# A change to a kernel

A Trainium2 kernel in raw Bass. Each change is traced through the code before it is run; then its result is given, and at the end why.

## The inputs

The reference program's inputs, by name, type and shape:

~~~text
x: float32 [6250, 256]
src: int32 [206250]
dst: int32 [206250]
edge_attr_3: float32 [206250, 3]
L0_gnn_W: float32 [256, 256]
L0_gnn_a_src: float32 [8, 32]
L0_gnn_a_dst: float32 [8, 32]
L0_gnn_edge_W: float32 [256, 3]
L0_gnn_edge_b: float32 [256]
L0_gnn_bias: float32 [256]
L0_mix_Wqkv: float32 [768, 256]
L0_mix_bqkv: float32 [768]
L0_mix_Wproj: float32 [256, 256]
L0_mix_bproj: float32 [256]
L0_mix_temperature: float32 [1, 8, 1, 1]
L0_ffn_Wr: float32 [256, 8]
L0_ffn_br: float32 [8]
L0_ffn_W1: float32 [8, 256, 256]
L0_ffn_b1: float32 [8, 256]
L0_ffn_g1: float32 [8, 256]
L0_ffn_be1: float32 [8, 256]
L0_ffn_m1: float32 [8, 256]
L0_ffn_v1: float32 [8, 256]
L0_ffn_W2: float32 [8, 256, 256]
L0_ffn_b2: float32 [8, 256]
L0_ffn_g2: float32 [8, 256]
L0_ffn_be2: float32 [8, 256]
L0_ffn_m2: float32 [8, 256]
L0_ffn_v2: float32 [8, 256]
L0_ffn_Wo: float32 [8, 256, 256]
L0_ffn_bo: float32 [8, 256]
~~~

## The kernel

This version passes the check below. Parts that the changes do not touch are left out, as marked.

~~~python
import numpy as np
import concourse.bass as bass
import concourse.mybir as mybir
from contextlib import ExitStack
F32 = mybir.dt.float32
BF16 = mybir.dt.bfloat16
I32 = mybir.dt.int32
ALU = mybir.AluOpType
ACT = mybir.ActivationFunctionType
AX = mybir.AxisListType.X
P = 128
C = 256
H = 8
HD = C // H
# ... lines 15 to 25 left out
VE = HD + 1
SRC_W = H * VE
EF = 3
EP = 3 * EF
DST_W = C
HALF = C + P
TG = 2
GE = TG * P
WN = P // 2
KW = 8
PRE_OF = 4
BATCHES = 8
NEG = -1.0e36
def wait(eng, sem, value):
    if not (isinstance(value, int) and value <= 0):
        eng.wait_ge(sem, value)
def ready(eng, sem, k, u, inc=1):
    wait(eng, sem[u], inc * (k + 1))
def freed(eng, sem, k, u, inc=1):
    wait(eng, sem[u], inc * k)
def before(eng, sem, k, u, inc=1):
# ... lines 47 to 114 left out
class Kit:
    def __init__(self, nc, stack, tag=""):
        self.nc, self.stack, self.tag, self.sems = nc, stack, tag, []
    def sb(self, name, shape, dt=F32):
        return self.stack.enter_context(self.nc.sbuf_tensor(self.tag + name, shape, dt))
    def ps(self, name, shape, dt=F32):
        return self.stack.enter_context(self.nc.psum_tensor(self.tag + name, shape, dt))
    def sem(self, name):
        self.sems.append(self.nc.alloc_semaphore(self.tag + name))
        return self.sems[-1]
# ... lines 125 to 127 left out
    def sem2(self, name, slots=2):
        return [self.sem(f"{name}_{u}") for u in range(slots)]
def row(d, i):
    return d[bass.ds(i, 1)]
def stage_start(nc, dims, ins, keep, scr):
    NT, N, T, S, NJ, NW = (dims[n] for n in ("NT", "N", "T", "S", "NJ", "NW"))
    TB = -(-T // P)
    SB = BATCHES
    SP = S // SB
    SH = S // 2
    PW = 3 * GE + 2
# ... lines 139 to 145 stand in the diff
        s = Kit(nc, st, "p_")
        w_nat = s.sb("w_nat", [P, 2, C])
        a_blk = s.sb("a_blk", [P, 2, H])
        stats = s.sb("stats", [P, NT, 6])
        t0 = s.sb("t0", [P, NT])
        t1 = s.sb("t1", [P, NT])
# ... lines 152 to 186 left out
        edge_rel = s.sb("edge_rel", [P, SP, SB, TG])
        edge_idx = s.sb("edge_idx", [P, SP, SB, TG], I32)
        jrow_i = edge_idx[:].rearrange("p q b t -> p (q b t)")[0:1, 0:S]
        trow_i = edge_idx[:].rearrange("p q b t -> p (q b t)")[0:1, S:2 * S]
        fl = s.sb("fl", [NW, KS, 2])
# ... lines 192 to 200 stand in the diff
        ps_r = [s.ps(f"ps_r{u}", [P, TG, P]) for u in range(2)]
        ps_j = [ps_h[u][:, 0:SH] for u in range(2)]
        ps_e, ps_jc = ps_h[2][0:NJ, 0:1], ps_h[2][:, 8:8 + SB]
        ps_fold, ps_b = ps_h[2][:, 32:32 + 2 * H].rearrange("p (c h) -> p c h", c=2), ps_h[2][0:1, C:2 * C]
        x_in = [s.sem(f"x_in{b}") for b in range(NX)]
# ... lines 206 to 243 left out
        rel_put = s.sem("rel_put")
        idx_put = s.sem("idx_put")
        stored = s.sem("stored")
        xn_made = s.sem("xn_made")
        xt_done = s.sem("xt_done")
# ... lines 249 to 260 stand in the diff
            @block.sync
            def _(sp):
                sp.dma_start(last_i[:], ins["group_last"]).then_inc(l_in, 16)
                def load_x(b):
                    sp.dma_start(x_all[:, b * XB:(b + 1) * XB, :], ins["x"][:, b * XB:(b + 1) * XB, :]).then_inc(x_in[b], 16)
# ... lines 266 to 271 left out
                for c in range(2):
                    sp.dma_start(w_h[:, c, :, 1:VE], ins["w_t"][:, c, :].rearrange("p (h d) -> p h d", d=HD)).then_inc(wh_in, 16)
# ... lines 274 to 279 left out
                for b in range(3, NX):
                    load_x(b)
                for i in range(NT + LAG):
                    if i < NT:
                        sp.wait_ge(hs_made, i + 1)
# ... lines 285 to 295 stand in the diff
                            sp.dma_start(keep["b_rows"][part:part + 1, :], keep["b_parts"][:, part, :]).then_inc(b_laid, 16)
                    if 12 <= i < 36 and i % 2 == 0:
                        sp.wait_ge(w_made, 1)
                        m = (i - 12) // 2
                        if m < 3:
                            sp.dma_start(keep["w_rows"][m:m + 1, :], w_parts[EF:EF + 1, m, :]).then_inc(w_laid, 16)
                        else:
                            part, n = (m - 3) // 3, (m - 3) % 3
# ... lines 304 to 311 stand in the diff
            @block.gpsimd
            def _(pool):
                nc.gpsimd.iota(steps_i, pattern=[[1, S]], base=0, channel_multiplier=0).then_inc(iotas, 1)
                nc.gpsimd.iota(scol_i[:], pattern=[[1, SB]], base=0, channel_multiplier=SB).then_inc(iotas, 1)
                nc.gpsimd.iota(iota_i[:], pattern=[[1, P]], base=0, channel_multiplier=0).then_inc(iotas, 1)
# ... lines 317 to 329 left out
                for b in range(SB):
                    pool.wait_ge(rel_made, b + 1)
                    pool.indirect_dma_start(out=got[0:SP, b, 0:GE], out_offset=None, in_=ins["src_rows"], in_offset=at(b)).then_inc(src_in, 16)
# ... lines 333 to 347 left out
            def _(pe):
# ... lines 349 to 366 left out
                def turn(i):
                    pe.wait_ge(xn_made, i + 1)
                    wait(pe, xnT_made, i - RT + 1)
                    for c in range(2):
                        last = PE.transpose(ps_t[i % RT][:, c, :], xn[:, i % R, c * P:(c + 1) * P], ident[:])
                    last.then_inc(xt_done, 1)
                def turn_rows(b):
# ... lines 374 to 379 left out
                    for t in range(TG):
# ... lines 381 to 388 left out
                for i in range(NT):
# ... lines 390 to 392 left out
                    wait(pe, hs_made, i - RT + 1)
                    for c in range(2):
                        last = PE.matmul(ps_h[i % RT][:, 0:SRC_W], x_all[:, i, c * P:(c + 1) * P], keep["w_h"][:, c, :], start=(c == 0), stop=(c == 1))
# ... lines 396 to 400 left out
            @block.scalar
            def _(act):
                def root(b):
                    act.wait_ge(var_made, b + 1)
                    A.activation(t1[:, batch(b)], var[:, batch(b)], ACT.Sqrt, bias=eps[:, 0:1]).then_inc(std_made, 1)
# ... lines 406 to 419 stand in the diff
                put(1)
                for i in range(NT + 2):
                    u = i % R
                    if i >= XB and i % XB == 0 and i // XB + 1 < NX:
                        root(i // XB + 1)
                    if i + 2 < NT:
                        put(i + 2)
# ... lines 427 to 437 stand in the diff
                        A.activation(edge_rel[:, :, b, :].rearrange("p q t -> p t q"), ps_r[b % 2][:, :, 0:SP], ACT.Copy, scale=-1.0).then_inc(rel_put, 1)
            @block.vector
            def _(dve):
                n = [0]
                def link(ins_):
# ... lines 443 to 445 left out
                def measure(i):
                    if i % XB == 0:
                        dve.wait_ge(x_in[i // XB], 16)
                    V.bn_stats(stats[:, i, :], x_all[:, i, :]).then_inc(stats_made, 1)
                def variance(b):
                    q = batch(b)
                    dve.wait_ge(stats_made, (b + 1) * XB)
                    V.tensor_tensor(t0[:, q], stats[:, q, 1], stats[:, q, 4], ALU.subtract)
# ... lines 454 to 462 left out
                def normalise(i):
                    wait(dve, xt_done, i - R + 1)
                    V.tensor_scalar(xn[:, i % R, :], x_all[:, i, :], keep["rstd"][:, i:i + 1], keep["nmr"][:, i:i + 1],
# ... lines 466 to 478 left out
                link(V.tensor_scalar(thr[:], steps[:, 0:NJ], float(WN), float(WN), ALU.mult, ALU.add))
# ... lines 480 to 502 left out
                link(V.tensor_tensor(tcol[0:SP], scol[0:SP], jcol[0:SP], ALU.subtract))
# ... lines 504 to 506 left out
                link(V.tensor_scalar(j64[0:SP], jcol[0:SP], float(WN), None, ALU.mult))
                dve.wait_ge(folded, 1)
                dve.wait_ge(wh_in, 32)
                for c in range(2):
                    V.tensor_copy(w_h[:, c, :, 0], ps_fold[:, c, :])
                dve.wait_ge(bias_in, 16 * 4)
# ... lines 513 to 529 stand in the diff
                    V.tensor_scalar(trow_i, trow, float(T - 1), None, ALU.min).then_inc(rows_made, 1)
                    V.tensor_scalar(jrow_i, jrow, float(NJ - 1), None, ALU.min).then_inc(rows_made, 1)
                def scales():
                    link(V.tensor_scalar(keep["c_out"][:, 0:H], keep["c_out"][:, 0:H], QK_SCALE ** 2, None, ALU.mult))
                    V.reciprocal(keep["c_out"][:], keep["c_out"][:])
                def bias_part(part):
                    if part:
                        link(V.tensor_tensor(b_all[:], b_all[:], keep["b_parts"][:, part - 1, :], ALU.subtract))
# ... lines 538 to 544 left out
                def edge_weights():
                    dve.wait_ge(edge_in, 16)
                    for part in range(3):
                        last = V.tensor_copy(w_parts[:, part, :], w_edge[:])
                        if part < 2:
                            link(last)
                            link(V.tensor_tensor(w_edge[:], w_edge[:], w_parts[:, part, :], ALU.subtract))
                    last.then_inc(w_made, 1)
                def relative(b):
# ... lines 554 to 556 left out
                    link(V.tensor_scalar(rel[0:SP, b, :], got[0:SP, b, :], j64[0:SP, b:b + 1], None, ALU.subtract))
                    V.tensor_scalar(rel[0:SP, b, :], rel[0:SP, b, :], -1.0, float(WN), ALU.max, ALU.min).then_inc(rel_made, 1)
# ... lines 559 to 590 left out
                for i in range(NT + 4):
                    n_ = i + R - 1
                    if n_ < NT:
                        if n_ % XB == 0 and n_ // XB > 1:
                            settle(n_ // XB)
                        normalise(n_)
                    if i + 2 * XB < NT:
# ... lines 598 to 607 stand in the diff
                        scales()
                    elif i == 2:
                        edge_weights()
                    elif 3 <= i < 6:
                        bias_part(i - 3)
                    elif 10 <= i < 10 + SB:
# ... lines 614 to 633 left out
def stage_kv(nc, dims, ins, keep, scr):
    NT, N = dims["NT"], dims["N"]
    V, A, PE = nc.vector, nc.scalar, nc.tensor
    RF, TD = 4, 2 * TG
# ... lines 638 to 640 left out
    with ExitStack() as st:
# ... lines 642 to 655 left out
        idx = s.sb("idx", [P, dims["S"] * TG], I32)
        rows = s.sb("rows", [P, RF, TD, SRC_W])
# ... lines 658 to 689 left out
        rows_in = s.sem2("rows_in", RF)
        rows_kept = s.sem2("rows_kept", RF)
        with nc.Block() as block:
            @block.scalar
            def _(act):
                def put_q(i):
                    act.wait_ge(qt_done, i + 1)
                    A.copy(keep["qT"][:, :, i * P:(i + 1) * P], turned[i % 2]).then_inc(qT_made, 1)
# ... lines 698 to 702 left out
                def values(i):
# ... lines 704 to 708 left out
                    else:
                        A.copy(vv[:, i % 3, :], ps_v[u][:, 0:C]).then_inc(vv_made, 1)
# ... lines 711 to 725 left out
                def put_k(i):
# ... lines 727 to 729 left out
                    A.copy(kp[:, u, :, KO + HD:KO + HD + 16], kp[:, u, :, KO:KO + 16])
                    A.copy(ps_k[:, u, :].rearrange("p (h d) -> p h d", h=H), kp[:, u, :, KO:KO + HD]).then_inc(k_put, 1)
# ... lines 732 to 752 left out
                for c in range(2):
                    A.copy(gsb[:, c, :], ps_g[c][:, 0:DUOS]).then_inc(g_put, 1)
            @block.tensor
            def _(pe):
# ... lines 757 to 759 left out
                def project(i):
# ... lines 761 to 764 left out
                    for c in range(2):
                        last = PE.matmul(ps_qk[u][:], keep["x_all"][:, i, c * P:(c + 1) * P], keep["w_qkv"][:, c, 0:2 * C], start=False, stop=(c == 1))
                    last.then_inc(qk_done, 1)
                def project_v(i):
# ... lines 769 to 771 left out
                    for c in range(2):
                        last = PE.matmul(ps_v[u][:, 0:C], keep["x_all"][:, i, c * P:(c + 1) * P], keep["w_qkv"][:, c, 2 * C:3 * C], start=(c == 0), stop=(c == 1))
# ... lines 774 to 921 left out
            def _(pool):
# ... lines 923 to 937 left out
                for q in range(NA):
                    u = q % RF
                    wait(pool, rows_kept[u], 16 * (q // RF))
                    for m in range(TD):
                        at = pre_turn(dims, q) * TD + m
                        released((q * TD + m) * 4 * (NT - 1) // (NA * TD))
# ... lines 944 to 946 left out
            def _(sp):
# ... lines 948 to 950 left out
                for q in range(NA):
                    u = q % RF
                    sp.wait_ge(rows_in[u], 16 * TD * (q // RF + 1))
                    sp.dma_start(scr["pre_rows"][q], rows[:, u].rearrange("p m w -> p (m w)")).then_inc(rows_kept[u], 16)
                for u in range(RF):
                    sp.wait_ge(rows_kept[u], 16 * len(range(u, NA, RF)))
        s.free()
def stage_mix(nc, dims, ins, keep, scr):
    NT, N, NP, NA = dims["NT"], dims["N"], dims["NP"], dims["NA"]
    SB = 7
    NS = NT // SB
    W = SB * P // 2
    M = W // HD
    U = 4 * NS
    RF, TD, FR = 4, 2 * TG, 3
    HH = H // 2
    V, A, PE = nc.vector, nc.scalar, nc.tensor
    qT = keep["qT"]
    with ExitStack() as st:
        s = Kit(nc, st, "m_")
        sel = s.sb("sel", [P, 4, FB])
        feats = s.sb("feats", [P, FR, HH, W])
        own = s.sb("own", [P, 2, W])
        pq = s.sb("pq", [P, W])
        pt = s.sb("pt", [P, W])
        den = s.sb("den", [P, M])
# ... lines 977 to 985 stand in the diff
        ps_n = [s.ps(f"ps_n{u}", [P, 512]) for u in range(2)]
        ps_x = s.ps("ps_x", [P, 512])
        ps_o = s.ps("ps_o", [P, 512])
        consts_in = s.sem("consts_in")
        sel_done = s.sem("sel_done")
# ... lines 991 to 1001 left out
        yn_made = s.sem("yn_made")
        o_done = s.sem("o_done")
        res_made = s.sem("res_made")
        x_in = s.sem2("x_in")
        x_stored = s.sem2("x_stored")
# ... lines 1007 to 1012 stand in the diff
        ef_stored = s.sem2("ef_stored")
        SP = dims["S"] // BATCHES
        def tiles_due(u):
            hb = u // 2 - 1
            if not 0 <= hb < 2 * NS:
# ... lines 1018 to 1020 left out
        def span(u):
            return u % 2, slice(u // 2 * W, (u // 2 + 1) * W)
        with nc.Block() as block:
            @block.sync
            def _(sp):
                sp.dma_start(sel[:], ins["sel"]).then_inc(consts_in, 16)
# ... lines 1027 to 1033 stand in the diff
                    if q % 6 == 5 and q // 6 < BATCHES:
                        b = q // 6
                        sp.wait_ge(ef_cast, 3 * (b + 1))
                        steps_of = scr["step_parts"].rearrange("(p u) r (q e) -> u q p r e", u=2, q=4)[b // 4, b % 4]
# ... lines 1038 to 1043 stand in the diff
            def _(pool):
                def released(e):
                    g, part = divmod(e, 2)
                    if part == 0:
                        pool.wait_ge(sel_done, g + 1)
                    else:
# ... lines 1050 to 1055 left out
                for q in range(NP - NA):
                    if q % 6 == 0 and q // 6 < BATCHES:
                        features(q // 6)
                    u = q % RF
                    wait(pool, rows_kept[u], 16 * (q // RF))
                    for m in range(TD):
                        at = pre_turn(dims, NA + q) * TD + m
                        released((q * TD + m) * (8 * U - 4) // ((NP - NA) * TD))
# ... lines 1064 to 1066 left out
            def _(pe):
# ... lines 1068 to 1075 left out
                def weigh(u, b):
# ... lines 1077 to 1084 left out
                    for r in range(HH):
                        q = slice(r * HD, (r + 1) * HD)
                        last = PE.matmul(ps_n[u % 2][q, 0:W], keep["gq"][0:FB, c, b, q], feats[0:FB, g % FR, r, :], start=False, stop=True, skip_group_check=True)
# ... lines 1088 to 1096 left out
                for u in range(U + 2):
                    c, n = span(u)
                    due = tiles_due(u)
                    for b in range(4):
                        if u < U:
# ... lines 1102 to 1107 left out
                        if b == 0:
                            if 0 < u <= U:
                                weigh(u - 1, 3)
                        elif u < U:
                            weigh(u, b - 1)
            @block.scalar
            def _(act):
# ... lines 1115 to 1119 left out
                for u in range(U + 3):
                    for b in range(4):
                        if u < U:
                            g = 4 * u + b
                            act.wait_ge(sel_done, g + 1)
                            wait(act, weighed, g - FR + 1)
                            for f in range(2):
                                A.activation(feats[0:FB, g % FR, 2 * f:2 * f + 2, :], ps_s[0:FB, 2 * f:2 * f + 2, 0:W], ACT.Square).then_inc(feat_made, 1)
                            if b == 2 and u + 1 < U:
                                own_squares(u + 1)
                    if u % 4 == 2 and u >= 6:
                        b = u // 4 - 1
                        act.wait_ge(res_made, SB * (b + 1))
                        act.dma_start(scr["x_mix"][b * SB:(b + 1) * SB].rearrange("g p w -> p g w"), xr[:, b % 2]).then_inc(x_stored[b % 2], 16)
                    if u % 4 == 3 and u >= 7 and u // 4 + 1 < NS:
                        b = u // 4 + 1
                        act.wait_ge(x_stored[b % 2], 16 * (b // 2))
                        act.dma_start(xr[:, b % 2], ins["x"][:, b * SB:(b + 1) * SB, :]).then_inc(x_in[b % 2], 16)
# ... lines 1138 to 1140 left out
            def _(dve):
# ... lines 1142 to 1167 left out
                    dve.wait_ge(rd_made, u + 1)
                    wait(dve, o_done, SB * (hb // 2 - 1))
                    V.scalar_tensor_tensor(out=ynT[:, hb // 2 % 2, c, hb % 2 * W:(hb % 2 + 1) * W], in0=ps_n[u % 2][:, 0:W], scalar=keep["v0"][:, c:c + 1],
                                           in1=rd[:, u % 2, :], op0=ALU.add, op1=ALU.mult).then_inc(yn_made, 1)
                def residual(i):
                    sb, t = i // SB, i % SB
# ... lines 1174 to 1179 stand in the diff
                        wait(dve, ef_stored[b % 2], 16 * (b // 2))
                    else:
                        dve.wait_ge(ef_left, 2 * b + part)
                    x = ef[0:SP, b % 2].rearrange("p (f e) -> p f e", e=GE)
                    y = e_parts[0:SP, b % 2, part * EF:(part + 1) * EF, :]
                    V.tensor_copy(y, x).then_inc(ef_cast, 1)
                    if part < 2:
                        dve.wait_ge(ef_cast, 3 * b + part + 1)
                        V.tensor_tensor(x, x, y, ALU.subtract).then_inc(ef_left, 1)
                for u in range(U + 2):
                    if u < U:
                        quadratic(u)
                    if 0 < u <= U:
                        divide(u - 1)
                    if u < U:
# ... lines 1195 to 1200 stand in the diff
def plan_dims(N, E):
    NT = -(-N // P)
    NJ = 2 * NT
    T = -(-E // GE)
    D = -(-(T + NJ - 1) // 4) * 2
# ... lines 1206 to 1214 left out
def lay_out(a):
# ... lines 1216 to 1218 left out
    NT, T = d["NT"], d["T"]
# ... lines 1220 to 1245 left out
    o["band_sum"] = np.concatenate([np.eye(WN, dtype=np.float32)] * 2, axis=0)
# ... lines 1247 to 1272 left out
    o["src_rows"] = src.reshape(T, GE)
# ... lines 1274 to 1285 left out
def stage_edges(nc, dims, ins, keep, scr):
    D, NW, NJ, T = dims["D"], dims["NW"], dims["NJ"], dims["T"]
    KS = 2 * KW
    TD = 2 * TG
    ED = 2 * GE
    LAG = KW + 3
    LEAD = 3
    R = 15
    RL = 3
    RP = 2
    V, A, PE = nc.vector, nc.scalar, nc.tensor
    sums = keep["sums"]
    with ExitStack() as st:
        s = Kit(nc, st, "s_")
        FR = 3 + 3 * EP
# ... lines 1301 to 1310 left out
        rows = s.sb("rows", [P, R, TD, SRC_W])
        table = s.sb("table", [P, RL, 2, HALF], BF16)
        feat = s.sb("feat", [P, RP, 2, ED], BF16)
        relb = s.sb("relb", [P, RP, 2, ED], BF16)
        hot = s.sb("hot", [P, 2, 2, ED], BF16)
        enc = s.sb("enc", [P, 3, 2, ED])
        hot_e = s.sb("hot_e", [P, 3, TD, WN])
        turns_w = s.sb("turns_w", [1, 4, 2 * KS], I32)
        idx_w = s.sb("idx_w", [P, 2, KS * TG], I32)
        rel_w = s.sb("rel_w", [P, 2, KS * TG])
        pen_w = s.sb("pen_w", [P, 2, 3 * GE + 2], BF16)
        chain_w = s.sb("chain_w", [H, 2, 2, 2 * KS])
        a_win = s.sb("a_win", [P, TG, P])
# ... lines 1324 to 1334 left out
        a_w = s.sb("a_w", [P, KW, TD, H])
# ... lines 1336 to 1347 left out
        turns_in = s.sem2("turns_in", 4)
        idx_in = s.sem2("idx_in")
        relw_in = s.sem2("relw_in")
        pen_in = s.sem2("pen_in")
        chain_in = s.sem2("chain_in")
        table_in = s.sem2("table_in", RL)
        feat_in = s.sem2("feat_in", RP)
        rel_in = s.sem2("rel_in", RP)
        rows_in = s.sem2("rows_in", R)
        RQ = 6
        kept_in = s.sem2("kept_in", RQ)
# ... lines 1359 to 1399 left out
        def rows_due(d):
            return 16 * TD * sum(not is_pre(dims, x) for x in range(d % R, d + 1, R))
        with nc.Block() as block:
            @block.sync
            def _(sp):
# ... lines 1405 to 1410 left out
                def load_idx(w):
                    wait(sp, awin_made, KW * (w - 1))
                    sp.dma_start(idx_w[:, w % 2, :], scr["edge_idx"][:, w * KS * TG:(w + 1) * KS * TG]).then_inc(idx_in[w % 2], 16)
                def load_dist(w):
                    wait(sp, hote_made, KW * (w - 1))
                    sp.dma_start(rel_w[:, w % 2, :], scr["edge_rel"][:, w * KS * TG:(w + 1) * KS * TG]).then_inc(relw_in[w % 2], 16)
# ... lines 1417 to 1423 left out
                def load_rel(g):
                    u = g % RP
                    wait(sp, hot_made, g - RP + 1)
                    sp.dma_start(relb[:, u].rearrange("p a e -> p (a e)"), scr["rel_rows"][4 * g:4 * g + 4].rearrange("s e -> (s e)").partition_broadcast(P)).then_inc(rel_in[u], 16)
                def load_feat(g):
                    u = g % RP
                    wait(sp, enc_done, 2 * (g - RP + 1))
                    sp.dma_start(feat[3:FR, u].rearrange("f a e -> f (a e)"), scr["step_parts"][g].unsqueeze(0).to_broadcast([3, EP, 4 * GE])).then_inc(feat_in[u], 16)
                blocks = []
                def load(d):
# ... lines 1434 to 1442 left out
                    for sub in range(2):
                        sp.dma_start(table[:, u, sub, :], row(scr["dst_parts"], blocks[2 * (k % 2) + sub]).rearrange("o c n w -> (o c n) w")).then_inc(table_in[u], 16)
# ... lines 1445 to 1470 left out
            def _(pool):
                def released(d, m):
                    tau, part = divmod(3 * (d - d % PRE_OF - LEAD) + 1 + TD * (d % PRE_OF) + m, 3)
                    if tau < LAG:
# ... lines 1475 to 1478 left out
                    elif part == 1:
                        pool.wait_ge(reduced, min(D, tau + 1))
                        wait(pool, weighed, tau - LAG + 1)
                    else:
                        wait(pool, summed[1], tau - LAG + 1)
                        wait(pool, added, 2 * (tau - LAG))
                for d in range(D):
# ... lines 1486 to 1491 left out
                    for m in range(TD):
                        released(d, m)
                        pool.indirect_dma_start(out=rows[:, d % R, m, :], out_offset=None, in_=scr["src_table"],
                                                in_offset=bass.IndirectOffsetOnAxis(ap=idx_w[:, w % 2, k * TD + m:k * TD + m + 1], axis=0)).then_inc(rows_in[d % R], 16)
            @block.tensor
            def _(pe):
                pe.wait_ge(set_up, 1)
                pe.wait_ge(c_in, 16 * 6)
                def encode(d):
                    pe.wait_ge(feat_in[d // 2 % RP], 16 * (d // 2 // RP + 1))
                    wait(pe, enc_made, d)
                    for c in range(2):
                        last = PE.matmul(ps_f[:, c, :], w_rows[:, c * P:(c + 1) * P], feat[:, d // 2 % RP, d % 2, :], start=True, stop=True)
                    last.then_inc(enc_done, 1)
                def spread_out(d):
# ... lines 1507 to 1511 left out
                    for sub in range(2):
                        for c in range(2):
                            PE.matmul(ps_d[:, c, sub * GE:(sub + 1) * GE], table[c * 64:(c + 1) * 64, u, sub, C:HALF],
# ... lines 1515 to 1532 left out
                def add_src(w):
                    pe.wait_ge(awin_made, min(D, KW * (w + 1)))
                    for t in range(TG):
                        last = PE.matmul(ps_s[:, t * P:(t + 1) * P], a_win[:, t, :], keep["ident"][:], start=False, stop=True, skip_group_check=True)
                    last.then_inc(x_done, 1)
                def aggregate(d):
# ... lines 1539 to 1543 left out
                    for sub in range(2):
                        for t in range(TG):
                            last = PE.matmul(ps_a[t * WN:(t + 1) * WN, sub, 0:SRC_W], hot_e[:, d % 3, 2 * sub + t, :], rows[:, d % R, 2 * sub + t, :],
# ... lines 1547 to 1550 left out
                for tau in range(D + LAG + 1):
# ... lines 1552 to 1562 left out
                    if k == 1 and 0 < w <= NW:
                        pe.wait_ge(ends_made, w)
                        wait(pe, weighed, tau - LAG)
# ... lines 1566 to 1568 left out
                    if k == 2 and 0 < w <= NW:
                        pe.wait_ge(carry_made, w)
                        wait(pe, weighed, tau - LAG)
                        PE.matmul(ps_c, head_row[:], carry[:], start=True, stop=True).then_inc(carry_done, 1)
                    if tau >= LAG + 1:
                        aggregate(tau - LAG - 1)
                    if k == 3 and 0 < w <= NW:
                        pe.wait_ge(prob_made, w)
                        wait(pe, weighed, KW * (w - 1))
                        for t in range(TG):
                            PE.matmul(ps_p.rearrange("p (k s t x) -> p t k s x", s=2, t=TG, x=H)[:, t], run_f[:, t * P:(t + 1) * P], perm[:],
# ... lines 1580 to 1583 left out
            def _(act):
# ... lines 1585 to 1588 left out
                def take_src(d):
# ... lines 1590 to 1597 left out
                    A.copy(a_win[:].rearrange("p t (c s k h) -> p s t c k h", c=2, s=2, k=KW)[:, :, :, :, k, :].rearrange("p s t c h -> p s t c h"),
                           rows[:, d % R].rearrange("p (s t) (c h e) -> p s t c h e", s=2, c=2, e=VE)[:, :, :, :, :, 0]).then_inc(awin_made, 1)
# ... lines 1600 to 1604 left out
                def starts(w):
# ... lines 1606 to 1608 left out
                    A.copy(first[:, w % 2, 0:1], h)
                    A.activation(first[:, w % 2, 1:2], h, ACT.Identity, scale=-1.0, bias=one[:, 0:1]).then_inc(first_made, 1)
                def keep_run(w):
                    u = w % 2
                    act.wait_ge(chained, w + 1)
                    A.copy(runs[:, 1 - u, 0:1], runs[:, u, KS:KS + 1]).then_inc(kept, 1)
# ... lines 1615 to 1631 left out
                def by_edge(w):
                    act.wait_ge(turned_, w + 1)
                    wait(act, exps_put, KW * w)
                    A.copy(a_w[:].rearrange("p k m h -> p (k m h)"), ps_p).then_inc(a_made, 1)
                def put_exps(d):
# ... lines 1637 to 1639 left out
                    A.copy(rows[:, d % R].rearrange("p t (h e) -> p t h e", e=VE)[:, :, :, 0], a_w[:, k]).then_inc(exps_put, 1)
                def one_hot(d):
# ... lines 1642 to 1645 left out
                    for m in range(TD):
                        A.activation(hot_e[:, d % 3, m, :], keep["iota_row"][:, 0:WN], ACT.Abs, bias=rel_w[:, w % 2, k * TD + m:k * TD + m + 1]).then_inc(dist_made, 1)
                    act.wait_ge(dist_made, TD * (d + 1))
# ... lines 1649 to 1652 left out
                for tau in range(D + LAG + 1):
# ... lines 1654 to 1673 left out
                    if 0 <= tau - LAG < D:
                        put_exps(tau - LAG)
                    if 0 <= tau - LAG + 1 < D:
                        one_hot(tau - LAG + 1)
            @block.vector
            def _(dve):
# ... lines 1680 to 1684 left out
                V.tensor_scalar(high[:], keep["iota_p"][:], float(WN), float(WN), ALU.is_ge, ALU.mult).then_inc(cleared, 1)
                dve.wait_ge(cleared, 3)
                V.tensor_tensor(p64[:], keep["iota_p"][:], high[:], ALU.subtract).then_inc(set_up, 1)
                dve.wait_ge(c_in, 16 * 6)
                dve.wait_ge(set_up, 1)
                def spreader(g):
                    dve.wait_ge(rel_in[g % RP], 16 * (g // RP + 1))
# ... lines 1692 to 1694 left out
                    V.tensor_scalar(hot[:, g % 2], relb[:, g % RP], p64[:, 0:1], None, ALU.is_equal).then_inc(hot_made, 1)
# ... lines 1696 to 1737 left out
                def shift(w):
# ... lines 1739 to 1741 left out
                    V.tensor_tensor(sc[:], sc[:], seg[:], ALU.subtract).then_inc(shifted, 1)
                def rescale(w, j):
                    dve.wait_ge(fac_made, w)
                    dve.wait_ge(added, KS * w)
                    y = sums[:, bass.ds(j, 1), :].rearrange("p o (h e) -> p (o h) e", e=VE)
                    V.tensor_tensor(y, y, fac[:].unsqueeze(2).to_broadcast([P, H, VE]), ALU.mult).then_inc(scaled, 1)
                held = []
                def add(d, sub):
# ... lines 1750 to 1761 left out
                    V.tensor_tensor(y, ps_a[:, sub, 0:SRC_W], y, ALU.add).then_inc(added, 1)
                def weigh(d):
                    w, k = win(d)
                    dve.wait_ge(a_made, w + 1)
                    v = rows[:, d % R].rearrange("p t (h e) -> p t h e", e=VE)[:, :, :, 1:VE]
                    by = ps_p[:, k * TD * H:(k + 1) * TD * H].rearrange("p (m h) -> p m h", h=H)
                    V.tensor_tensor(v, v, by.unsqueeze(3).to_broadcast([P, TD, H, HD]), ALU.mult).then_inc(weighed, 1)
                spreader(0)
                spreader(1)
                NZ = -(-NJ // LAG)
                for tau in range(D + LAG + 1):
# ... lines 1773 to 1779 left out
                    if tau < LAG:
                        V.memset(sums[:, tau * NZ:min(NJ, (tau + 1) * NZ), :], 0.0).then_inc(cleared, 1)
                    if tau == LAG:
                        dve.wait_ge(cleared, 3 + LAG)
# ... lines 1784 to 1788 left out
                    if 0 <= tau - LAG < D and chain != 3:
                        weigh(tau - LAG)
# ... lines 1791 to 1796 left out
                    if tau >= LAG + 1:
                        add(tau - LAG - 1, 0)
# ... lines 1799 to 1802 left out
                    if tau >= LAG + 1:
                        add(tau - LAG - 1, 1)
# ... lines 1805 to 1808 left out
                    elif chain == 3:
                        weigh(tau - LAG)
        s.free()
def stage_combine(nc, dims, ins, keep, scr):
    NT = dims["NT"]
    SB = 7
    NG = NT // SB
    R = 3
    LATE = 2 * SB + R + 2
    V, A, PE = nc.vector, nc.scalar, nc.tensor
    sums, norm = keep["sums"], keep["norm"]
    x1, gate, xT = keep["y_all"], keep["gate"], keep["xT"]
    with ExitStack() as st:
        s = Kit(nc, st, "b_")
        band_sum = s.sb("band_sum", [P, WN])
# ... lines 1824 to 1844 left out
        banded = s.sem2("banded", R)
        den_made = s.sem("den_made")
        inv_made = s.sem("inv_made")
        divided = s.sem2("divided", R)
# ... lines 1849 to 1869 left out
        with nc.Block() as block:
# ... lines 1871 to 1888 left out
            def _(dve):
# ... lines 1890 to 1894 left out
                def invert(i):
                    u = i % R
                    dve.wait_ge(banded[u], i // R + 1)
                    V.tensor_scalar(den[:, i % 2], ps_n[u][:, 0:SRC_W].rearrange("p (h e) -> p h e", e=VE)[:, :, 0], DEN_MIN, None, ALU.max).then_inc(den_made, 1)
                def divide(i):
# ... lines 1900 to 1906 left out
                    V.tensor_tensor(agg[:, i % 2, :].rearrange("p (h d) -> p h d", d=HD),
                                    ps_n[u][:, 0:SRC_W].rearrange("p (h e) -> p h e", e=VE)[:, :, 1:VE],
# ... lines 1909 to 1918 left out
                def add_means(g):
                    b = batch(g)
                    dve.wait_ge(stats_made, SB * (g + 1))
                    V.tensor_tensor(apart[:, b], stats[:, b, 1], stats[:, b, 4], ALU.subtract).then_inc(apart_made, 1)
# ... lines 1923 to 1978 left out
                for q in "12":
                    link(V.tensor_tensor(norm["b" + q][:], norm["b" + q][:], norm["m" + q][:], ALU.subtract))
# ... lines 1981 to 1991 left out
                V.tensor_tensor(lg, lg, top[:].unsqueeze(2).to_broadcast([P, NT, EXPERTS]), ALU.subtract).then_inc(shifted, 1)
# ... lines 1993 to 1997 left out
            def _(act):
                def normalise(i):
                    A.activation(xT[:, :, i * P:(i + 1) * P], x1[:, i, :].rearrange("p (c n) -> p c n", c=2), ACT.Identity, scale=rstd[:, i:i + 1], bias=nmr[:, i:i + 1]).then_inc(xn_made, 1)
                def put(i):
                    act.wait_ge(turned_x, i + 1)
                    A.copy(xT[:, :, i * P:(i + 1) * P], ps_t[i % 2][:]).then_inc(xT_made, 1)
# ... lines 2004 to 2021 left out
            def _(pe):
# ... lines 2023 to 2035 left out
                for i in range(NT + LATE + 2):
                    if i < NT:
                        u = i % R
                        wait(pe, divided[u], i // R)
                        for b in range(2):
                            last = PE.matmul(ps_n[u][b * WN:(b + 1) * WN, 0:SRC_W], band_sum[:], sums[:, 2 * i + b, :], start=True, stop=True)
# ... lines 2042 to 2048 left out
    NT = dims["NT"]
    SB = 7
# ... lines 2051 to 2150 left out
def build(nc, dims, ins, out):
    NT, S = dims["NT"], dims["S"]
    def dram(name, shape, dt=F32):
        return nc.dram_tensor("scratch_" + name, shape, dt, kind="Internal").ap()
    NJ, NW, KS = dims["NJ"], dims["NW"], 2 * KW
    scr = dict(
        src_rows=dram("src_rows", (NT, P, SRC_W)), dst_parts=dram("dst_parts", (NJ, 2, WN, HALF), BF16),
# ... lines 2158 to 2160 left out
        edge_rel=dram("edge_rel", (P, S * TG)), edge_idx=dram("edge_idx", (P, S * TG), I32),
        step_parts=dram("step_parts", (S // 4, EP, 4 * GE), BF16),
        pre_rows=dram("pre_rows", (dims["NP"], P, 2 * TG * SRC_W)))
    scr["src_table"] = scr["src_rows"].rearrange("t p w -> (t p) w")
    with ExitStack() as whole:
        kit = Kit(nc, whole, "k_")
        keep = dict(ident=kit.sb("ident", [P, P]), w_rows=kit.sb("w_rows", [P, C], BF16), iota_row=kit.sb("iota_row", [P, P]), iota_p=kit.sb("iota_p", [P, 1]))
        with ExitStack() as part:
            kit = Kit(nc, part, "kn_")
            keep.update(
                x_all=kit.sb("x_all", [P, NT, C]), w_proj=kit.sb("w_proj", [P, 2, C]), ones_p=kit.sb("ones_p", [P, P], BF16),
                b_rows=kit.sb("b_rows", [P, 3 * C], BF16), gq=kit.sb("gq", [P, 2, 4, P]), own_blk=kit.sb("own_blk", [P, 2, P]), lin_blk=kit.sb("lin_blk", [P, 2, P]),
                den_blk=kit.sb("den_blk", [P, 2, P]), ls=kit.sb("ls", [P, 2]), v0=kit.sb("v0", [P, 2]))
            keep.update(w_qkv=kit.sb("w_qkv", [P, 2, 3 * C]), c_out=kit.sb("c_out", [P, 2 * H]), in_range=kit.sb("in_range", [P, 1]), tcol_i=kit.sb("tcol_i", [P, BATCHES], I32))
            with ExitStack() as nodes:
                kit_s = Kit(nc, nodes, "kq_")
                keep.update(w_h=kit_s.sb("w_h", [P, 2, SRC_W]), b_parts=kit_s.sb("b_parts", [1, 3, 3 * C], BF16),
# ... lines 2178 to 2182 left out
        with ExitStack() as part:
            kit = Kit(nc, part, "ke_")
            keep["sums"] = kit.sb("sums", [P, NJ, SRC_W])
# ... lines 2186 to 2207 left out
~~~

## The check

Each version is built for the chip and then run in the instruction-level simulator with its race detector on. The run must end, and the outputs must be finite and agree with the reference within bounds. A version can fail by a data race, a semaphore race, a deadlock, NaN or inf, wrong values, a read of memory that it has not written, or a refusal by the build. The simulator fills memory that was never written with NaN and refuses most reads of bytes that still belong to an earlier tile.

## Change 1, to the kernel above

~~~diff
--- before.py
+++ after.py
@@ -139,7 +139,7 @@
     KS = 2 * KW
     NX = 7
     XB = NT // NX
-    R, RT, RP, LAG = 6, 3, 8, 5
+    R, RT, LAG = 6, 3, 5
     V, A, PE = nc.vector, nc.scalar, nc.tensor
     x_all, ident = keep["x_all"], keep["ident"]
     with ExitStack() as st:
@@ -192,9 +192,6 @@
         chain = s.sb("chain", [NW, 2, 2 * KS])
         xn = s.sb("xn", [P, R, C])
         hs = s.sb("hs", [P, R, SRC_W])
-        parts = s.sb("parts", [P, RP, 2, HALF], BF16)
-        rest = s.sb("rest", [P, RP, C])
-        heads = hs[:].rearrange("p u (h e) -> p u h e", e=VE)
         w_h = keep["w_h"][:].rearrange("p c (h e) -> p c h e", e=VE)
         ps_t = [s.ps(f"ps_t{u}", [P, 2, P]) for u in range(RT)]
         ps_h = [s.ps(f"ps_h{u}", [P, 512]) for u in range(RT)]
@@ -249,12 +246,7 @@
         xnT_made = s.sem("xnT_made")
         h_done = s.sem("h_done")
         hs_made = s.sem("hs_made")
-        part0 = s.sem("part0")
-        rest1 = s.sem("rest1")
-        part1 = s.sem("part1")
-        part2 = s.sem("part2")
         h_stored = s.sem2("h_stored", R)
-        d_stored = s.sem2("d_stored", RP)
         def batch(b):
             return slice(b * XB, (b + 1) * XB)
         with nc.Block() as block:
@@ -285,11 +277,6 @@
                         sp.dma_start(scr["src_rows"][i], hs[:, i % R, :]).then_inc(h_stored[i % R], 16)
                     if i == 3:
                         sp.dma_start(keep["w_qkv"][:], ins["w_qkv_t"]).then_inc(qkv_in, 16)
-                    if i >= LAG:
-                        d = i - LAG
-                        sp.wait_ge(part2, d + 1)
-                        for b in range(2):
-                            sp.dma_start(scr["dst_parts"][2 * d + b].rearrange("c n w -> n c w"), parts[b * WN:(b + 1) * WN, d % RP]).then_inc(d_stored[d % RP], 16)
                     if i == 8:
                         sp.wait_ge(b_made, 1)
                         for part in range(3):
@@ -304,8 +291,6 @@
                             sp.dma_start(keep["w_rows"][3 + part * EP + n * EF:3 + part * EP + (n + 1) * EF, :], w_parts[0:EF, part, :]).then_inc(w_laid, 16)
                 for u in range(R):
                     sp.wait_ge(h_stored[u], 16 * len(range(u, NT, R)))
-                for u in range(RP):
-                    sp.wait_ge(d_stored[u], 32 * len(range(u, NT, RP)))
                 sp.wait_ge(qkv_in, 16)
                 sp.wait_ge(b_laid, 48)
                 sp.wait_ge(w_laid, 16 * 12)
@@ -406,14 +391,6 @@
                 def put(i):
                     act.wait_ge(xt_done, i + 1)
                     A.copy(x_all[:, i, :].rearrange("p (c n) -> p c n", c=2), ps_t[i % RT][:]).then_inc(xnT_made, 1)
-                def first_part(i):
-                    u = i % RP
-                    act.wait_ge(hs_made, i + 1)
-                    wait(act, d_stored[u], 32 * (i // RP))
-                    A.copy(parts[:, u, 0, 0:C].rearrange("p (h d) -> p h d", d=HD), heads[:, i % R, :, 1:VE]).then_inc(part0, 1)
-                def second_part(i):
-                    act.wait_ge(rest1, i + 1)
-                    A.copy(parts[:, i % RP, 1, 0:C], rest[:, i % RP, :]).then_inc(part1, 1)
                 root(0)
                 root(1)
                 put(0)
@@ -427,11 +404,7 @@
                     if i < NT:
                         act.wait_ge(h_done, i + 1)
                         wait(act, h_stored[u], 16 * (i // R))
-                        wait(act, rest1, i - R + 1)
                         A.copy(hs[:, u, :], ps_h[i % RT][:, 0:SRC_W]).then_inc(hs_made, 1)
-                        first_part(i)
-                    if i > 1:
-                        second_part(i - 2)
                     if 14 <= i < 14 + 2 * SB and i % 2 == 0:
                         b = (i - 14) // 2
                         act.wait_ge(turned_, b + 1)
@@ -513,17 +486,6 @@
                 b_mix = b_all[:, 2 * C:3 * C]
                 link(V.tensor_tensor(b_mix, b_mix, b_gnn[:], ALU.add))
                 V.tensor_tensor(b_mix, b_mix, ps_b, ALU.add).then_inc(opened, 1)
-                def middle(i):
-                    u = i % RP
-                    dve.wait_ge(part0, i + 1)
-                    wait(dve, part2, i - RP + 1)
-                    V.tensor_tensor(rest[:, u, :].rearrange("p (h d) -> p h d", d=HD), heads[:, i % R, :, 1:VE],
-                                    parts[:, u, 0, 0:C].rearrange("p (h d) -> p h d", d=HD), ALU.subtract).then_inc(rest1, 1)
-                def low(i):
-                    u = i % RP
-                    dve.wait_ge(part1, i + 1)
-                    V.tensor_tensor(parts[:, u, :, C:HALF], rest[:, u, :].rearrange("p (c n) -> p c n", c=2),
-                                    parts[:, u, 1, 0:C].rearrange("p (c n) -> p c n", c=2), ALU.subtract).then_inc(part2, 1)
                 def rows_of_steps():
                     dve.wait_ge(jrow_made, 2)
                     link(V.tensor_tensor(trow, steps[0:1, :], jrow, ALU.subtract))
@@ -598,10 +560,6 @@
                         measure(i + 2 * XB)
                         if i % XB == XB - 1:
                             variance(i // XB + 2)
-                    if 1 <= i <= NT:
-                        middle(i - 1)
-                    if i >= 4:
-                        low(i - 4)
                     if i == 0:
                         rows_of_steps()
                     elif i == 1:
@@ -977,9 +935,13 @@
         rows_d = s.sb("rows_d", [P, M, HD])
         rd = s.sb("rd", [P, 2, W])
         ynT = s.sb("ynT", [P, 2, 2, 2 * W])
-        xr = s.sb("xr", [P, 2, SB, C])
+        xr = keep["x_all"][:, 25:25 + 2 * SB, :].rearrange("p (b t) c -> p b t c", b=2)
         idx = s.sb("idx", [P, dims["S"] * TG], I32)
         rows = keep["x_all"][:].rearrange("p t c -> p (t c)")[:, 0:RF * TD * SRC_W].rearrange("p (u m w) -> p u m w", u=RF, m=TD)
+        hs = keep["x_all"][:].rearrange("p t c -> p (t c)")[:, RF * TD * SRC_W:(RF * TD + 4) * SRC_W].rearrange("p (u w) -> p u w", u=4)
+        heads = hs.rearrange("p u (h e) -> p u h e", e=VE)
+        parts = s.sb("parts", [P, 4, 2, HALF], BF16)
+        rest = keep["x_all"][:, 24, :]
         ef = s.sb("ef", [P, 2, EF * GE])
         e_parts = s.sb("e_parts", [P, 2, EP, GE], BF16)
         ps_s = s.ps("ps_s", [P, HH, 512])
@@ -1007,6 +969,12 @@
         idx_in = s.sem("idx_in")
         rows_in = s.sem2("rows_in", RF)
         rows_kept = s.sem2("rows_kept", RF)
+        hs_in = s.sem2("hs_in", 4)
+        part0 = s.sem("part0")
+        rest1 = s.sem("rest1")
+        part1 = s.sem("part1")
+        part2 = s.sem("part2")
+        d_stored = s.sem2("d_stored", 4)
         ef_in = s.sem2("ef_in")
         ef_cast = s.sem("ef_cast")
         ef_left = s.sem("ef_left")
@@ -1027,7 +995,22 @@
                 sp.dma_start(idx[:], scr["edge_idx"]).then_inc(idx_in, 16)
                 for b in range(2):
                     sp.dma_start(xr[:, b], ins["x"][:, b * SB:(b + 1) * SB, :]).then_inc(x_in[b], 16)
+                def load_hs(i):
+                    wait(sp, part2, i - 3)
+                    sp.dma_start(hs[:, i % 4], scr["src_rows"][i]).then_inc(hs_in[i % 4], 16)
+                def store_parts(i):
+                    sp.wait_ge(part2, i + 1)
+                    for b in range(2):
+                        sp.dma_start(scr["dst_parts"][2 * i + b].rearrange("c n w -> n c w"), parts[b * WN:(b + 1) * WN, i % 4]).then_inc(d_stored[i % 4], 16)
+                for i in range(3):
+                    load_hs(i)
                 for q in range(NP - NA):
+                    for i in range(3, NT):
+                        if i - 2 + i // 16 == q:
+                            load_hs(i)
+                    for i in range(NT):
+                        if i + 3 + i // 10 == q:
+                            store_parts(i)
                     u = q % RF
                     sp.wait_ge(rows_in[u], 16 * TD * (q // RF + 1))
                     sp.dma_start(scr["pre_rows"][NA + q], rows[:, u].rearrange("p m w -> p (m w)")).then_inc(rows_kept[u], 16)
@@ -1038,6 +1021,8 @@
                         sp.dma_start(steps_of, e_parts[0:SP, b % 2]).then_inc(ef_stored[b % 2], 16)
                 for u in range(RF):
                     sp.wait_ge(rows_kept[u], 16 * len(range(u, NP - NA, RF)))
+                for u in range(4):
+                    sp.wait_ge(d_stored[u], 32 * len(range(u, NT, 4)))
                 for u in range(2):
                     sp.wait_ge(ef_stored[u], 16 * len(range(u, BATCHES, 2)))
             @block.gpsimd
@@ -1174,6 +1159,20 @@
                     dve.wait_ge(o_done, i + 1)
                     dve.wait_ge(x_in[sb % 2], 16 * (sb // 2 + 1))
                     V.tensor_tensor(xr[:, sb % 2, t, :], ps_o[:, 0:C], xr[:, sb % 2, t, :], ALU.add).then_inc(res_made, 1)
+                def parted(i):
+                    u = i % 4
+                    x = rest.rearrange("p (h d) -> p h d", d=HD)
+                    dve.wait_ge(hs_in[u], 16 * (i // 4 + 1))
+                    wait(dve, d_stored[u], 32 * (i // 4))
+                    V.tensor_copy(parts[:, u, 0, 0:C].rearrange("p (h d) -> p h d", d=HD), heads[:, u, :, 1:VE]).then_inc(part0, 1)
+                    dve.wait_ge(part0, i + 1)
+                    wait(dve, part2, i)
+                    V.tensor_tensor(x, heads[:, u, :, 1:VE], parts[:, u, 0, 0:C].rearrange("p (h d) -> p h d", d=HD), ALU.subtract).then_inc(rest1, 1)
+                    dve.wait_ge(rest1, i + 1)
+                    V.tensor_copy(parts[:, u, 1, 0:C], rest).then_inc(part1, 1)
+                    dve.wait_ge(part1, i + 1)
+                    V.tensor_tensor(parts[:, u, :, C:HALF], rest.rearrange("p (c n) -> p c n", c=2),
+                                    parts[:, u, 1, 0:C].rearrange("p (c n) -> p c n", c=2), ALU.subtract).then_inc(part2, 1)
                 def split(b, part):
                     if part == 0:
                         dve.wait_ge(ef_in[b % 2], 16 * (b // 2 + 1))
@@ -1195,6 +1194,9 @@
                         invert(u)
                     for i in tiles_due(u):
                         residual(i)
+                    if u < U:
+                        for i in range(NT * u // U, NT * (u + 1) // U):
+                            parted(i)
                     if u > 1 and (u - 2) // 3 < BATCHES:
                         split((u - 2) // 3, (u - 2) % 3)
         s.free()
~~~

### Trace

1. The diff, in order.
 - `stage_start`: constant `RP` goes, as do the buffers `parts`, `rest`, the view `heads`, the semaphores `part0`, `rest1`, `part1`, `part2`, `d_stored`, the SP stores into `dst_parts`, and the final `d_stored` waits.
 - ACT there loses `first_part`, `second_part` and the `rest1` wait before the `hs` copy. DVE loses `middle` and `low`.
 - `stage_mix` buffers: `xr` becomes a view of `x_all` tiles 25 to 38; `hs`, `heads` and `rest` are views of `x_all`; `parts` is a new SBUF tensor with 4 slots.
 - `stage_mix` semaphores: `hs_in` (4), `part0`, `rest1`, `part1`, `part2`, `d_stored` (4).
 - SP of `stage_mix`: `load_hs` and `store_parts`, placed by trip `q`, plus final `d_stored` waits.
 - DVE of `stage_mix`: `parted(i)`, called before `split` in each trip.

2. Is an `hs` slot in `stage_start` still safe to overwrite? The remaining readers are the DMA to `src_rows`, and `wait(act, h_stored[u], 16 * (i // R))` covers it. At i=6, slot 0, the wait is 16, met by the store of tile 0. The readers behind the removed `rest1` wait were `first_part` and `middle`, both gone. The question closes.

3. Did the removed DVE waits order anything else? At trip i, `low(i - 4)` waited for `part1`, which implied only `rest1` of tile i-4, issued at trip i-3. The bias step at trip 4 reads what trip 3 wrote, and `part1` of tile 0 points back only to trip 1, so that pair never rested on it. The body of `bias_part` is partly left out; the removed waits did not serve it.

4. Views in `x_all`, counted in fp32 elements: `rows` takes RF\*TD\*SRC_W = 4\*4\*264 = 4224, so 0 to 4223. `hs` takes 4\*264 = 1056, so 4224 to 5279. `rest` is tile 24: 6144 to 6399. `xr` begins at 6400 and ends at 39\*256 = 9984. The four are disjoint. In the printed lines of `stage_mix`, no other operand uses `x_all`; NT must be at least 39, and `plan_dims` is partly left out. Space: `xr` frees 2\*7\*256\*4 = 14336 bytes, `parts` takes 4\*2\*384\*2 = 6144, so the stage shrinks.

5. Data of `hs`: `scr["src_rows"][i]` is written in `stage_start`, whose SP waits for all `h_stored` before ending. `parted` waits `hs_in[u]` for 16\*(i//4+1) before reading. Slot reuse: `load_hs(i)` waits `part2` ≥ i-3, which means that tile i-4 is finished, the last holder of the slot. For i=4 that is `part2` ≥ 1. Closed. All operands of `parted` are SBUF, bf16 or fp32, starting at partition 0, so the two tensor inputs share a quadrant.

6. Same-engine order in `parted`: the Trainium skill's page on VectorE says that a read after a write on that engine needs a semaphore. `part0` ≥ i+1 precedes the subtract, `rest1` ≥ i+1 the copy, `part1` ≥ i+1 the last subtract. `rest` is one buffer: overwriting it for tile i follows `wait(dve, part2, i)`. The `parts` slot is guarded by `d_stored[u]` ≥ 32\*(i//4), two stores of 16 each. Two DMAs of one tile share a semaphore, but the wait asks for both in full, and the next tile of that slot is stored only after `part2` for it. No intermediate value is used. Closed.

7. Can SP and DVE block each other through `load_hs`? SP trip q holds load i with i-2+i//16 == q. Load 3 is at q=1, load 4 at q=2, load 7 at q=5, load 8 at q=6. Load 7 waits `part2` ≥ 4; `parted(3)` is done at DVE trip 2, since each trip takes i from NT\*u//U to NT\*(u+1)//U. With U = 4\*NS and NS = NT//7, NT/U = 7/4 for NT a multiple of 7, which the stage's batches of 7 require. So u=0 takes tile 0; u=1 takes 1, 2; u=2 takes 3, 4; u=3 takes 5, 6; u=4 takes 7; u=5 takes 8, 9. Load 7 by itself does not block.

8. Stores: i+3+i//10 == q puts store 0 at q=3, store 1 at q=4, store 2 at q=5, store 3 at q=6. `parted(4)` (u=2) needs store 0. SP reaches q=3 once the rows of trips 0 to 2 have arrived; no `ef` wait stands before it. `parted(5)` needs store 1, at q=4; `parted(6)` needs store 2, at q=5, and stores come near the top of a trip. The gathers are gated by `released`, whose second branch is left out; the printed first branch asks for `sel_done`. No cycle is visible so far.

9. `parted(7)` at u=4: slot 3, `wait(dve, d_stored[3], 32)`. Only store 3 raises `d_stored[3]` this early, and it belongs to SP trip 6. What stands in SP trip 5? `if q % 6 == 5 and q // 6 < BATCHES` is true with b=0, so `sp.wait_ge(ef_cast, 3 * (b + 1))` asks for 3. SP cannot begin trip 6 before that.

10. Who raises `ef_cast` to 3? Each `split(b, part)` raises it by one. The call is `split((u - 2) // 3, (u - 2) % 3)` for u > 1: u=2 gives (0,0), u=3 gives (0,1), u=4 gives (0,2). The third increment is in DVE trip 4. In that trip the diff puts `for i in range(...): parted(i)` ahead of `split`, so `parted(7)` stands first on the DVE queue. Its instructions are in program order and the wait blocks everything behind it.

11. The circle: DVE in trip 4 waits `d_stored[3]` ≥ 32; store 3 stands behind SP's wait `ef_cast` ≥ 3 in trip 5; `ef_cast` stands at 2 until `split(0, 2)`, which is behind the DVE wait. Might another queue help? `d_stored` is raised only in `store_parts` on SP and `ef_cast` only in `split` on DVE. The values of NP-NA and NT do not enter, as 7\*4//4 = 7 and 7\*5//4 = 8 hold for any multiple of 7. The circle forms on every schedule.

12. Weighing: the data path of the split parts, its slots and its views close wherever the lines are printed. Everything in the first three DVE trips of `stage_mix` has its waits met by earlier work. The first fault expected is the mutual wait at DVE trip 4 and SP trip 5, certain rather than a matter of timing. The forecast is a deadlock in `stage_mix`, with no race or wrong value seen to precede it.

Verdict before the run: it deadlocks (chance of passing: 4 in 100).

### Result

The version deadlocked.

~~~text
DeadlockException: Deadlock detected!
simulate(): machine quiescent with 43 timeline(s) still parked — deadlock:
  core 0 I-10184: parked on SemWait { wait: SyncWait { sync_type: semaphore, id: 101, ant_name: Some("m_sel_done"), wait_mode: sem_ge_imm, wait_value: Some(25), wait_reg: None }, receive_overhead_ns: 4 }
  core 0 I-10796: parked on SemWait { wait: SyncWait { sync_type: semaphore, id: 140, ant_name: Some("m_d_stored_3"), wait_mode: sem_ge_imm, wait_value: Some(32), wait_reg: None }, receive_overhead_ns: 7 }
  core 0 I-7200: parked on SemWait { wait: SyncWait { sync_type: semaphore, id: 143, ant_name: Some("m_ef_cast"), wait_mode: sem_ge_imm, wait_value: Some(3), wait_reg: None }, receive_overhead_ns: 0 }
  core 0 I-7723: parked on SemWait { wait: SyncWait { sync_type: semaphore, id: 127, ant_name: Some("m_rows_kept_2"), wait_mode: sem_ge_imm, wait_value: Some(32), wait_reg: None }, receive_overhead_ns: 8 }
  core 0 I-8841: parked on SemWait { wait: SyncWait { sync_type: semaphore, id: 115, ant_name: Some("m_res_made"), wait_mode: sem_ge_imm, wait_value: Some(6), wait_reg: None }, receive_overhead_ns: 29 }
[cut]
~~~

## Trying a fix

Steps 9 to 11 found this fault. The printed message, cut at its end, shows `m_d_stored_3` waited for at 32, which `parted(7)` asks, and `m_ef_cast` at 3, SP's wait in trip 5. A repair must run `split(0, 2)` before `parted(7)`; exchanging the two groups does so in every trip.

~~~diff
--- before.py
+++ after.py
@@ -1195,9 +1195,9 @@
                     for i in tiles_due(u):
                         residual(i)
+                    if u > 1 and (u - 2) // 3 < BATCHES:
+                        split((u - 2) // 3, (u - 2) % 3)
                     if u < U:
                         for i in range(NT * u // U, NT * (u + 1) // U):
                             parted(i)
-                    if u > 1 and (u - 2) // 3 < BATCHES:
-                        split((u - 2) // 3, (u - 2) % 3)
         s.free()
 def plan_dims(N, E):
~~~

`split(b, 2)` at DVE trip 3b+4 now precedes that trip's `parted` calls. Up to trip 3b+3 the stores they need stand at SP trip 6b+5 or earlier, ahead of that trip's `ef_cast` wait; b=0 is exact: `parted(6)` needs store 2 at trip 5. The left-out second branch of `released` and the value of NP-NA remain risks: a gather gated too late, or a last store without a trip, would still deadlock. No buffer or count changes, so passing is likely. Chance of passing: 82 in 100.

The patched version passed the check.

The run confirms the exchange under the simulator's schedule; the patched version was not run on a chip. It cures the circle and keeps the whole change. It gives up only the place of `parted` ahead of `split` in a DVE trip. "A repair must run `split(0, 2)` before `parted(7)`" is too strong: issuing store 3 before SP's `ef_cast` wait, or moving that wait behind it, would open this circle too.

## Why change 1 failed

Each queue executes its waits in program order, so an increment queued behind a wait cannot help to meet it. Before the change no store of `parts` stood in these `stage_mix` loops: `split` waited for no such store, so SP's `ef_cast` wait for batch b held up nothing that `split(b, 2)` needed. A chip would hang as well: the Trainium skill's page on hangs names unsatisfiable semaphore waits as a cause.

The trace in hindsight. The forecast before the first run was right, and steps 9 to 11 decided it; they hold. Step 8 says that SP reaches q=3 once the rows of trips 0 to 2 have arrived; it leaves out that `load_hs(4)` in trip 2 also waits for `part2` ≥ 1, which `parted(0)` in DVE trip 0 meets. Step 8 also left the gathers' `released` partly open because a branch is not printed; `m_rows_kept_2` ≥ 32 shows that Pool had come as far as q=10, so the gathers were not what stopped SP at trip 5. Step 4 looked for other users of `x_all` in printed lines only, and step 3 left the body of `bias_part` open. The deadlock settled neither, but the patched version keeps both choices and passed.

To carry over. When new work with a slot ring is placed ahead of existing work on one queue, and its stores ahead of or behind an existing wait on another, list both queues trip by trip and check that the store freeing each slot is issued before any wait that needs work queued behind that slot's next user.
